# A change to a kernel

A Trainium2 kernel in raw Bass. Each change is traced through the code before it is run; then its result is given, and at the end why.

## The inputs

From the reference program:

~~~python
kernel_name = 'mk_decoder_postln_d1_seqx_r8_24f122'
~~~

The reference program's inputs, by name, type and shape:

~~~text
x: float32 [16, 128, 256]
ctx_512: float32 [16, 128, 64]
L0_attn_Wqkv_w: float32 [288, 256]
L0_attn_Wqkv_b: float32 [288]
L0_attn_out_w: float32 [256, 256]
L0_attn_out_b: float32 [256]
L0_ffn_gate_w: float32 [256, 8]
L0_ffn_base_gate_up: float32 [256, 1024]
L0_ffn_base_down: float32 [512, 256]
L0_ffn_expert_gate_up: float32 [8, 256, 1024]
L0_ffn_expert_down: float32 [8, 512, 256]
~~~

## The kernel

This version passes the check below. Parts that the changes do not touch are left out, as marked.

~~~python
from contextlib import ExitStack
import numpy as np
import concourse.bass as bass
from concourse import mybir
F32 = mybir.dt.float32
F32R = mybir.dt.float32r
BF16 = mybir.dt.bfloat16
ALU = mybir.AluOpType
ACT = mybir.ActivationFunctionType
AX = mybir.AxisListType
B, S, D = 16, 128, 256
HEADS, HD = 16, 16
XKV, XG, XD = 8, 4, 8
INNER, EXPERTS = 512, 8
P = 128
QKV = D + 2 * HD
# ... lines 17 to 22 left out
TILES = GROUP // P
# ... lines 24 to 26 left out
PE_ORDER = [
    ("s_proj", 0, 1), ("c_max", 2, 0), ("s_main", 0, 2), ("s_turn", 0, 3), ("c_max", 3, 0), ("s_res", 0, 1),
    ("c_sum", 1, -1), ("s_main", 1, 2), ("c_shift", 0, 0), ("c_sum", 2, -1), ("s_max", 0, 3), ("c_sum", 3, -1),
    ("c_main", 0, 0), ("c_out", 0, -1), ("s_sum", 0, 2), ("c_main", 1, 0), ("c_out", 1, -1), ("s_max", 1, 3),
    ("c_turn", 0, 1), ("c_main", 2, 0), ("s_out", 0, 2), ("c_max", 0, 1), ("s_qkv", 0, 4), ("s_sum", 1, 2),
# ... lines 32 to 46 stand in the diff
    ("s_max", 1, 3), ("c_res", 0, -1), ("s_den", 0, 2), ("c_stats", 0, -1), ("c_max", 0, 1), ("s_bias", 0, 4),
# ... lines 48 to 55 stand in the diff
]
DELTAS = [d for order in (PE_ORDER, ACT_ORDER, DVE_ORDER, POOL_ORDER, SP_ORDER) for _, _, d in order]
FIRST_STEP, LAST_STEP = -max(DELTAS), B - 1 - min(DELTAS)
# ... lines 59 to 61 left out
SCORE_USE = {"s_max": ("s_max_read", 2), "s_main": ("s_exp", 2), "c_max": ("c_max_read", 4), "c_main": ("c_exp", 4)}
PROB_USE = {"s_exp": ("s_summed", 2), "c_exp": ("c_summed", 4)}
SUM_USE = {"s_sum": ("s_sum_read", 2), "c_sum": ("c_sum_read", 2)}
MISC_USE = {
# ... lines 66 to 77 stand in the diff
        self.off, self.i, self.stride = off, i, stride
    def at(self, per, plus=0):
        v = per * self.off + plus
# ... lines 81 to 84 left out
    def odd(self):
# ... lines 86 to 89 left out
def wait(eng, sem, seq, per=1, upto=None):
    assert seq.i is None or seq.exists
    if seq.exists:
        eng.wait_ge(sem, seq.at(per, per if upto is None else upto))
class Ring:
# ... lines 95 to 99 left out
    def slot(self, stage, unit, seq, part=0):
        n = self._at(stage, unit, part)
        return ((seq.off - self.uses[n][3]) * len(self.uses) + n) % self.slots
    def wait_free(self, eng, sems, stage, unit, seq, part=0):
        n = self._at(stage, unit, part)
        at = (seq.off - self.uses[n][3]) * len(self.uses) + n
        while True:
# ... lines 107 to 113 left out
            if before.exists:
                eng.wait_ge(sems[name], before.at(per, upto))
                return
def rings():
    score, prob, summed, misc = [], [], [], []
    for stage, unit, delta in ACT_ORDER:
# ... lines 120 to 122 left out
    for stage, unit, delta in PE_ORDER:
# ... lines 124 to 129 left out
        for part, (name, per, upto) in enumerate(MISC_USE.get(stage, [])):
            misc.append((stage, unit, part, delta, name, per, unit + 1 if upto is None else upto))
    return Ring(2, score), Ring(4, prob), Ring(2, summed), Ring(2, misc)
def decoder_layer(nc, x, xT, ctx, ctxT, wqkvT, bqkv, woT, bo, gate_w, base_gu, base_down, exp_gu, exp_down, consts, out):
    with ExitStack() as both:
        def sb(name, shape, dt=F32, scope=both):
            return scope.enter_context(nc.sbuf_tensor(name, shape, dt))
# ... lines 137 to 152 left out
def load_net(eng, net, raw_gu, raw_down, loaded, gu, down):
    g = gu if net is None else gu[bass.ds(net, 1)].squeeze(0) if not isinstance(net, int) else gu[net]
    d = down if net is None else down[bass.ds(net, 1)].squeeze(0) if not isinstance(net, int) else down[net]
    eng.dma_start(raw_gu[:], g.rearrange("(k p) n -> p k n", p=P)).then_inc(loaded, 16)
    eng.dma_start(raw_down[:], d.rearrange("(k p) n -> p k n", p=P)).then_inc(loaded, 16)
def attention(nc, x, xT, ctx, ctxT, wqkvT, bqkv, woT, bo, consts, stream, ident, eps, base_gu, base_down,
# ... lines 159 to 161 left out
    score_ring, prob_ring, sum_ring, misc_ring = rings()
    with ExitStack() as scope:
        def sb(name, shape, dt=F32):
            return scope.enter_context(nc.sbuf_tensor(name, shape, dt))
        def two(name, shape, dt=F32):
            return [sb(f"{name}{p}", shape, dt) for p in range(2)]
        scores = scope.enter_context(nc.psum_tensor("scores", [P, 2, 1024], F32))
        sums = scope.enter_context(nc.psum_tensor("sums", [P, 2, 512], F32))
        misc = scope.enter_context(nc.psum_tensor("misc", [P, 2, 512], F32))
# ... lines 171 to 175 left out
        raw_wqkv, raw_wo = sb("raw_wqkv", [P, 2, QKV]), sb("raw_wo", [P, 2, D])
        wqkv_hi, wqkv_lo = sb("wqkv_hi", [P, 2, QKV], F32R), sb("wqkv_lo", [P, 2, QKV], F32R)
        wo_hi, wo_lo = sb("wo_hi", [P, 2, D], F32R), sb("wo_lo", [P, 2, D], F32R)
        b_qkv, b_o = sb("b_qkv", [P, QKV]), sb("b_o", [P, D])
        xT_in, x_in = two("xT_in", [P, 2, S]), two("x_in", [P, D])
        ctxT_in, ctx_in = two("ctxT_in", [96, 2, S]), two("ctx_in", [P, XKV * XD])
        xT_hi, xT_lo = two("xT_hi", [P, 2, S], F32R), two("xT_lo", [P, 2, S], F32R)
        x_bias = two("x_bias", [P, D])
        qkv = sb("qkv", [P, QKV])
# ... lines 185 to 195 stand in the diff
        rows_c = sb("rows_c", [P, 8, 96], F32R)
# ... lines 197 to 219 stand in the diff
        x_loaded = [scope.enter_context(nc.semaphore(f"x_loaded{p}")) for p in range(2)]
        ctx_loaded = [scope.enter_context(nc.semaphore(f"ctx_loaded{p}")) for p in range(2)]
        wo_loaded = scope.enter_context(nc.semaphore("wo_loaded"))
        def f32(ap):
            return ap.bitcast(F32)
        def run(eng, order, stages):
            def step(s, i=None):
                for stage, unit, delta in order:
                    seq = Seq(s + delta, i, UNROLL)
                    if seq.exists:
                        stages[stage](seq, unit)
            for s in range(FIRST_STEP, LOOP_FROM):
                step(s)
            with eng.Fori(0, LOOP_STEPS // UNROLL) as i:
                for u in range(UNROLL):
                    step(LOOP_FROM + u, i)
            for s in range(LOOP_FROM + LOOP_STEPS, LAST_STEP + 1):
                step(s)
# ... lines 238 to 255 stand in the diff
            sp.dma_start(raw_wqkv[:], wqkvT.rearrange("(k p) n -> p k n", p=P)).then_inc(sem["weights_loaded"], 16)
            sp.dma_start(cst[:], consts[:, 0:CONST_COLS - EXPERTS]).then_inc(sem["consts_loaded"], 16)
            sp.dma_start(b_qkv[:], bqkv.partition_broadcast(P)).then_inc(sem["weights_loaded"], 16)
# ... lines 259 to 261 left out
            def load_xT(seq, unit):
                tokens = bass.ds(seq.at(S), S)
                wait(sp, sem["xT_split"], seq.back(2))
                sp.dma_start(xT_in[seq.odd][:], xT.rearrange("(k p) t -> p k t", p=P)[:, :, tokens])\
                    .then_inc(xT_loaded[seq.odd], 16)
                if seq.i is None and seq.off == 0:
                    load_wo()
            def load_x(seq, unit):
                tokens = bass.ds(seq.at(S), S)
                wait(sp, sem["x_biased"], seq.back(2))
                sp.dma_start(x_in[seq.odd][:], x[tokens, :]).then_inc(x_loaded[seq.odd], 16)
            def load_ctx(seq, unit):
                tokens = bass.ds(seq.at(S), S)
                wait(sp, sem["ctx_k_lo"], seq.back(2))
                wait(sp, sem["ctx_v_set"], seq.back(2))
                sp.dma_start(ctxT_in[seq.odd][:], ctxT[:, :, tokens]).then_inc(ctx_loaded[seq.odd], 16)
                sp.dma_start(ctx_in[seq.odd][:], ctx[tokens, :]).then_inc(ctx_loaded[seq.odd], 16)
# ... lines 279 to 281 left out
                    sp.dma_start(raw_gate[:], gate_w.rearrange("(k p) n -> p k n", p=P)).then_inc(sem["gate_loaded"], 16)
                    sp.dma_start(descending[:], consts[:, CONST_COLS - EXPERTS:]).then_inc(sem["gate_loaded"], 16)
            run(sp, SP_ORDER, dict(load_xT=load_xT, load_x=load_x, load_ctx=load_ctx, load_base=load_base))
# ... lines 285 to 297 stand in the diff
                wait(pool, sem["xT_hi_set"], seq)
                pool.tensor_tensor(xT_lo[p][:], xT_in[p][:], f32(xT_hi[p][:]), ALU.subtract).then_inc(sem["xT_split"], 1)
# ... lines 300 to 309 stand in the diff
                if seq.i is None and seq.off == 0:
# ... lines 311 to 320 stand in the diff
                wait(pool, sem["c_main_full"], seq.back(2), 4)
                for a in range(2):
                    ins = pool.tensor_tensor(
# ... lines 324 to 335 stand in the diff
                k = seq.off % 2
                hi, lo, raw = ((gu_hi0[:, k, :], gu_lo0[:, k, :], raw_gu0[:, k, :]) if seq.off < 2 else
                               (down_hi0[:, 2 * k:2 * k + 2], down_lo0[:, 2 * k:2 * k + 2], raw_down0[:, 2 * k:2 * k + 2]))
                pool.wait_ge(raw_loaded[0], 32)
                pool.tensor_scalar(hi, raw, 1.0, None, ALU.mult).then_inc(sem["net0_hi"], 1)
                pool.wait_ge(sem["net0_hi"], seq.off + 1)
                low = pool.tensor_tensor(lo, raw, f32(hi), ALU.subtract)
                if k:
                    low.then_inc(gu_split if seq.off < 2 else down_split, 1)
                if seq.off == 3:
                    pool.wait_ge(sem["gate_loaded"], 32)
# ... lines 347 to 353 stand in the diff
                p = seq.odd
                wait_loaded(act, ctx_loaded, seq, 2)
                wait(act, sem["ctx_k_set"], seq.back(1))
                act.copy(k_split[:], ctxT_in[p][:]).then_inc(sem["ctx_k_hi"], 1)
            def c_values(seq, unit):
                p = seq.odd
# ... lines 360 to 366 stand in the diff
                wait(act, sem["s_qkv_full"], seq.back(2))
                act.copy(xT_hi[p][:], xT_in[p][:]).then_inc(sem["xT_hi_set"], 1)
                if seq.i is None and seq.off == 0:
                    act.wait_ge(wo_loaded, 32)
                    act.copy(wo_hi[:], raw_wo[:]).then_inc(sem["w_hi"], 1)
            def s_rows(seq, unit):
                p = seq.odd
                wait(act, sem["s_qkv_read"], seq)
                wait(act, sem["s_k_full"], seq.back(1))
                wait(act, sem["s_summed"], seq.back(2), 2)
                q = qkv[:, 0:D].rearrange("p (n c) -> p n c", c=32)
# ... lines 378 to 380 left out
                act.copy(v_s[p][:, :, 0:HD], qkv[:, D + HD:QKV].unsqueeze(1).broadcast_to([P, 2, HD])).then_inc(sem["s_rows_hi"], 1)
            def s_turn(seq, unit):
                wait(act, sem["s_main_full"], seq.back(2), 2)
                for u in range(2):
                    n = misc_ring.slot("s_turn", 0, seq, u)
                    wait(act, sem["s_q_full"], seq, 2, u + 1)
                    act.copy(q_s[seq.odd][0:96, 4 * u:4 * u + 4, :], misc[0:96, n, :].rearrange("p (n t) -> p n t", n=4))\
                        .then_inc(sem["s_q_read"], 1)
            def exp_unit(stage, scores_stage, unit, seq, per, scale, full, exped):
                n, m = score_ring.slot(scores_stage, unit, seq), prob_ring.slot(stage, unit, seq)
                wait(act, sem[full], seq, per, unit + 1)
                prob_ring.wait_free(act, sem, stage, unit, seq)
                act.activation(prob[:, m, :], scores[:, n, :], ACT.Exp, scale=scale).then_inc(sem[exped], 1)
            def s_exp(seq, unit):
# ... lines 395 to 404 stand in the diff
                wait(act, sem["s_out_full"], seq.back(1), 2, unit + 1)
                act.copy(sumT_s[:, unit, :], sums[:, n, :]).then_inc(sem["s_sum_read"], 1)
            def c_read(seq, a):
                n = sum_ring.slot("c_sum", 2 * a, seq)
                wait(act, sem["c_summed"], seq, 4, 2 * a + 2)
                wait(act, sem["c_out_full"], seq.back(1), 2, a + 1)
                act.copy(sumT_c[:, a, :], sums[:, n, :]).then_inc(sem["c_sum_read"], 1)
            def s_proj(seq, unit):
                n = misc_ring.slot("s_proj", 0, seq)
                wait(act, sem["s_ctx_full"], seq)
                wait(act, sem["s_res_full"], seq.back(1))
                act.copy(ctxT_hi[:], misc[:, n, 0:2 * S].rearrange("p (k t) -> p k t", k=2)).then_inc(sem["s_ctx_hi"], 1)
            def log(k, seq):
                wait(act, sem[f"{k}_mv"], seq)
                wait(act, sem[f"{k}_rsqrt0"], seq.back(1))
                act.activation(norm[k]["ln"][:], norm[k]["mv"][:, 1:2], ACT.Ln, bias=eps[:]).then_inc(sem[f"{k}_ln"], 1)
# ... lines 421 to 424 left out
            def s_log(seq, unit):
                log("s", seq)
            def s_rsqrt(seq, unit):
                rsqrt("s", seq)
            def c_log(seq, unit):
                log("c", seq)
            def c_rsqrt(seq, unit):
                rsqrt("c", seq)
            def c_rows(seq, unit):
                wait(act, sem["x1_set"], seq)
                wait(act, sem["c_q_full"], seq.back(1), 2)
# ... lines 436 to 440 left out
                ins.then_inc(sem["c_rows_hi"], 1)
            def c_turn(seq, unit):
                wait(act, sem["c_main_full"], seq.back(2), 4)
                for u in range(2):
                    n = misc_ring.slot("c_turn", 0, seq, u)
                    wait(act, sem["c_q_full"], seq, 2, u + 1)
                    act.copy(q_c[seq.odd][0:96, 4 * u:4 * u + 4, :], misc[0:96, n, :].rearrange("p (n t) -> p n t", n=4))\
                        .then_inc(sem["c_q_read"], 1)
            act.preload_act_table_set("natural_log_exp_and_others")
            act.wait_ge(sem["weights_loaded"], 32)
# ... lines 451 to 459 stand in the diff
            dve.memset(eps[:], EPS).then_inc(sem["tables"], 1)
            dve.wait_ge(sem["consts_loaded"], 16)
            dve.tensor_copy(ident_r[:], cst[:, 0:P]).then_inc(sem["tables"], 1)
            dve.wait_ge(sem["w_hi"], 1)
            dve.tensor_tensor(wqkv_lo[:], raw_wqkv[:], f32(wqkv_hi[:]), ALU.subtract).then_inc(sem["w_split"], 1)
            dve.tensor_copy(ident[:], cst[:, 0:P])
            dve.tensor_copy(ident_b[:], cst[:, 0:P])
            dve.tensor_copy(mask_qk[:], cst[:, P:2 * P].unsqueeze(1).broadcast_to([P, 4, P]))
            dve.tensor_copy(mask_kq[:], cst[:, 2 * P:3 * P].unsqueeze(1).broadcast_to([P, 4, P]))
            for p in range(2):
                dve.tensor_copy(k_s[p][96:128], blk_s[96:128].unsqueeze(2).broadcast_to([32, 2, S]))
                for a in range(2):
                    ins = dve.tensor_copy(k_c[p][96:128, a], blk_c[96:128].unsqueeze(2).broadcast_to([32, 4, S]))
            ins.then_inc(sem["tables"], 1)
            def s_bias(seq, unit):
                n = misc_ring.slot("s_qkv", 0, seq)
                wait(dve, sem["s_qkv_full"], seq)
# ... lines 477 to 491 stand in the diff
                wait(dve, sem["s_main_full"], seq.back(2), 2)
                dve.tensor_tensor(k_s[seq.odd][0:96], misc[0:96, n, 0:S].unsqueeze(1).broadcast_to([96, 2, S]),
                                  blk_s[0:96].unsqueeze(2).broadcast_to([96, 2, S]), ALU.mult).then_inc(sem["s_k_read"], 1)
            def row_max(stage, unit, seq, per, full, read, out_, shifted):
                n = score_ring.slot(stage, unit, seq)
# ... lines 497 to 499 left out
                dve.tensor_reduce(out_[:, 8 * unit:8 * unit + 8], scores[:, n, :].rearrange("p (h k) -> p h k", k=S),
                                  AX.X, ALU.max).then_inc(sem[read], 1)
            def s_max(seq, unit):
                row_max("s_max", unit, seq, 2, "s_max_full", "s_max_read", max_s, "s_shift_full")
            def c_max(seq, unit):
                row_max("c_max", unit, seq, 4, "c_max_full", "c_max_read", max_c, "c_shift_full")
            def shift_rows(stage, seq, q, neg, full, read):
                n = misc_ring.slot(stage, 0, seq)
                wait(dve, sem[full], seq)
                dve.tensor_tensor(q[seq.odd][96:128], misc[0:32, n, 0:S].unsqueeze(1).broadcast_to([32, 8, S]),
                                  neg.unsqueeze(2).broadcast_to([32, 8, S]), ALU.mult).then_inc(sem[read], 1)
            def s_shift(seq, unit):
                shift_rows("s_shift", seq, q_s, neg_s, "s_shift_full", "s_shift_read")
            def c_shift(seq, unit):
                shift_rows("c_shift", seq, q_c, neg_c, "c_shift_full", "c_shift_read")
            def s_den(seq, b):
                n = misc_ring.slot("s_out", b, seq)
# ... lines 517 to 533 stand in the diff
                dve.tensor_tensor(ctxT_lo[:], misc[:, n, 0:2 * S].rearrange("p (k t) -> p k t", k=2), f32(ctxT_hi[:]),
                                  ALU.subtract).then_inc(sem["s_ctx_read"], 1)
            def s_res(seq, unit):
                n = misc_ring.slot("s_res", 0, seq)
                wait(dve, sem["s_res_full"], seq)
                wait(dve, sem["x_biased"], seq)
                wait(dve, sem["x1_set"], seq.back(2))
                dve.tensor_tensor(pre1[seq.odd][:], misc[:, n, 0:D], x_bias[seq.odd][:], ALU.add).then_inc(sem["s_res_read"], 1)
            def s_stats(seq, unit):
                wait(dve, sem["s_res_read"], seq)
                stats("s", seq, pre1[seq.odd])
            def c_stats(seq, unit):
                wait(dve, sem["c_res"], seq)
# ... lines 547 to 552 left out
            def c_aggr(seq, unit):
# ... lines 554 to 561 left out
            def newton(k, seq, unit):
                r, t, mv, done = norm[k]["r"], norm[k]["t"], norm[k]["mv"], sem[f"{k}_newton"]
                if unit == 0:
                    wait(dve, sem[f"{k}_rsqrt0"], seq)
                    wait(dve, sem["x1_set" if k == "s" else "x2_set"], seq.back(1))
                    dve.tensor_scalar(t[:, 0:1], mv[:, 1:2], EPS, r[:], ALU.add, ALU.mult).then_inc(done, 1)
                elif unit == 1:
                    wait(dve, done, seq, 3, 1)
                    dve.tensor_scalar(t[:, 1:2], t[:, 0:1], r[:], -0.5, ALU.mult, ALU.mult).then_inc(done, 1)
                else:
                    wait(dve, done, seq, 3, 2)
                    dve.scalar_tensor_tensor(t[:, 2:3], t[:, 1:2], 1.5, r[:], ALU.add, ALU.mult).then_inc(done, 1)
# ... lines 574 to 577 left out
            def s_ln(seq, unit):
                wait(dve, sem["s_newton"], seq, 3)
                if seq.i is not None or seq.off >= UNROLL:
                    wait(dve, sem["c_res"], seq.back(UNROLL))
                dve.tensor_scalar(x1[seq.off % UNROLL][:], pre1[seq.odd][:], norm["s"]["mv"][:, 0:1], norm["s"]["t"][:, 2:3],
                                  ALU.subtract, ALU.mult).then_inc(sem["x1_set"], 1)
            def c_keys(seq, unit):
                p = seq.odd
                wait(dve, sem["ctx_k_hi"], seq)
                dve.tensor_tensor(k_split[64:96], ctxT_in[p][64:96], f32(k_split[64:96]), ALU.subtract).then_inc(sem["ctx_k_lo"], 1)
            def c_rows(seq, unit):
                wait(dve, sem["c_rows_hi"], seq)
                for a in range(2):
                    ins = dve.tensor_tensor(
                        rows_c[:, 4 * a:4 * a + 4, 32:64].rearrange("p g (j d) -> p g j d", j=4),
                        x1[seq.off % UNROLL][:, P * a:P * a + P].rearrange("p (j g d) -> p g j d", j=4, g=4),
                        f32(rows_c[:, 4 * a:4 * a + 4, 0:32]).rearrange("p g (j d) -> p g j d", j=4), ALU.subtract)
                ins.then_inc(sem["c_rows_lo"], 1)
            def c_den(seq, a):
                n = misc_ring.slot("c_out", a, seq)
# ... lines 598 to 610 stand in the diff
                wait(dve, sem["c_ctx"], seq, 2)
                wait(dve, sem["x1_set"], seq)
                wait(dve, sem["x2_set"], seq.back(2))
                dve.tensor_tensor(pre2[seq.odd][:], ctx_c[:], x1[seq.off % UNROLL][:], ALU.add).then_inc(sem["c_res"], 1)
            def c_ln(seq, unit):
                wait(dve, sem["c_newton"], seq, 3)
                dve.tensor_scalar(stream[:, bass.ds(seq.at(1), 1), :].squeeze(1), pre2[seq.odd][:], norm["c"]["mv"][:, 0:1],
# ... lines 618 to 624 stand in the diff
        @block.tensor
        def _(pe):
            def three(out_, a_hi, a_lo, w_hi, w_lo, first, last):
# ... lines 628 to 630 left out
            def s_qkv(seq, unit):
                p, n = seq.odd, misc_ring.slot("s_qkv", 0, seq)
                wait(pe, sem["xT_split"], seq)
                misc_ring.wait_free(pe, sem, "s_qkv", 0, seq)
                for k in range(2):
                    mm = three(misc[:, n, 0:QKV], xT_hi[p][:, k, :], xT_lo[p][:, k, :], wqkv_hi[:, k, :], wqkv_lo[:, k, :],
                               k == 0, k == 1)
                mm.then_inc(sem["s_qkv_full"], 1)
            def s_turn(seq, unit):
                wait(pe, sem["s_rows_lo"], seq)
                if seq.i is None and seq.off == 0:
                    pe.wait_ge(sem["tables"], 3)
                for u in range(2):
                    n = misc_ring.slot("s_turn", 0, seq, u)
                    misc_ring.wait_free(pe, sem, "s_turn", 0, seq, u)
                    for j in range(4):
                        mm = pe.transpose(misc[0:96, n, S * j:S * j + S].bitcast(F32R), rows_s[:, 4 * u + j, :], ident_r[:])
                    mm.then_inc(sem["s_q_full"], 1)
                n = misc_ring.slot("s_turn", 0, seq, 2)
                misc_ring.wait_free(pe, sem, "s_turn", 0, seq, 2)
                pe.transpose(misc[0:96, n, 0:S].bitcast(F32R), rows_s[:, 8, :], ident_r[:]).then_inc(sem["s_k_full"], 1)
            def s_max(seq, unit):
# ... lines 653 to 655 left out
                score_ring.wait_free(pe, sem, "s_max", unit, seq)
                for bank in range(2):
                    at = 512 * bank
                    pe.matmul(scores[:, n, at:at + 512], ident_b[:], mask_qk[:], start=True, stop=False)
                    for v in range(2):
                        mm = pe.matmul(scores[:, n, at + 256 * v:at + 256 * v + 256], q_s[p][0:96, 4 * unit + 2 * bank + v, :],
                                       k_s[p][0:96], start=False, stop=(v == 1))
                mm.then_inc(sem["s_max_full"], 1)
            def shift(stage, seq, maxima, read, per, full):
                n = misc_ring.slot(stage, 0, seq)
                wait(pe, sem[read], seq, per)
                misc_ring.wait_free(pe, sem, stage, 0, seq)
                pe.transpose(misc[0:32, n, 0:S], maxima[:], ident[:]).then_inc(sem[full], 1)
            def s_shift(seq, unit):
                shift("s_shift", seq, max_s, "s_max_read", 2, "s_shift_full")
            def c_shift(seq, unit):
                shift("c_shift", seq, max_c, "c_max_read", 4, "c_shift_full")
            def s_main(seq, b):
                p, n = seq.odd, score_ring.slot("s_main", b, seq)
                wait(pe, sem["s_shift_read"], seq)
                score_ring.wait_free(pe, sem, "s_main", b, seq)
                for bank in range(2):
                    at = 512 * bank
                    pe.matmul(scores[:, n, at:at + 512], ident_b[:], mask_kq[:], start=True, stop=False)
                    mm = pe.matmul(scores[:, n, at:at + 512], k_s[p][:, b, :], q_s[p][:, 4 * bank:4 * bank + 4, :],
                                   start=False, stop=True)
# ... lines 682 to 694 stand in the diff
                wait(pe, sem[read], seq, 2, unit + 1)
                misc_ring.wait_free(pe, sem, stage, unit, seq)
                for j in range(4):
                    mm = pe.transpose(misc[:, n, S * j:S * j + S], source[:, unit, S * j:S * j + S], ident[:])
                mm.then_inc(sem[full], 1)
            def s_out(seq, b):
                turn_sums("s_out", seq, b, sumT_s, "s_sum_read", "s_out_full")
            def c_out(seq, a):
                turn_sums("c_out", seq, a, sumT_c, "c_sum_read", "c_out_full")
            def s_proj(seq, unit):
                n = misc_ring.slot("s_proj", 0, seq)
                wait(pe, sem["s_ctx"], seq, 2)
                misc_ring.wait_free(pe, sem, "s_proj", 0, seq)
                for k in range(2):
                    mm = pe.transpose(misc[:, n, S * k:S * k + S], ctx_s[seq.odd][:, P * k:P * k + P], ident[:])
                mm.then_inc(sem["s_ctx_full"], 1)
            def s_res(seq, unit):
                n = misc_ring.slot("s_res", 0, seq)
                wait(pe, sem["s_ctx_read"], seq)
                if seq.i is None and seq.off == 0:
                    pe.wait_ge(sem["wo_split"], 1)
                misc_ring.wait_free(pe, sem, "s_res", 0, seq)
                for k in range(2):
                    mm = three(misc[:, n, 0:D], ctxT_hi[:, k, :], ctxT_lo[:, k, :], wo_hi[:, k, :], wo_lo[:, k, :],
                               k == 0, k == 1)
                mm.then_inc(sem["s_res_full"], 1)
            def c_turn(seq, unit):
                wait(pe, sem["c_rows_lo"], seq)
                for u in range(2):
                    n = misc_ring.slot("c_turn", 0, seq, u)
                    misc_ring.wait_free(pe, sem, "c_turn", 0, seq, u)
                    for j in range(4):
                        mm = pe.transpose(misc[0:96, n, S * j:S * j + S].bitcast(F32R), rows_c[:, 4 * u + j, :], ident_r[:])
                    mm.then_inc(sem["c_q_full"], 1)
            def c_max(seq, unit):
                p, n = seq.odd, score_ring.slot("c_max", unit, seq)
                wait(pe, sem["c_q_read"], seq, 2, unit // 2 + 1)
                wait(pe, sem["ctx_k_set"], seq)
                score_ring.wait_free(pe, sem, "c_max", unit, seq)
                for v in range(2):
                    mm = pe.matmul(scores[:, n, 512 * v:512 * v + 512], q_c[p][0:96, 2 * unit + v, :],
                                   k_c[p][0:96, unit // 2], start=True, stop=True)
                mm.then_inc(sem["c_max_full"], 1)
            def c_main(seq, unit):
                p, n, a = seq.odd, score_ring.slot("c_main", unit, seq), unit // 2
                wait(pe, sem["c_shift_read"], seq)
                score_ring.wait_free(pe, sem, "c_main", unit, seq)
                for v in range(2):
                    mm = pe.matmul(scores[:, n, 512 * v:512 * v + 512], k_c[p][:, a, 2 * (unit % 2) + v, :],
                                   q_c[p][:, 4 * a:4 * a + 4, :], start=True, stop=True)
                mm.then_inc(sem["c_main_full"], 1)
# ... lines 746 to 760 stand in the diff
                         s_proj=s_proj, s_res=s_res, c_turn=c_turn, c_max=c_max, c_shift=c_shift, c_main=c_main,
                         c_sum=c_sum, c_out=c_out))
def experts(nc, exp_gu, exp_down, stream, ident, eps, router, weights0, out):
    raw_gate, gate_hi, gate_lo, descending = router
    raw_gu0, raw_down0, gu_hi0, gu_lo0, down_hi0, down_lo0, raw_loaded, gu_split, down_split = weights0
    with ExitStack() as scope:
        def sb(name, shape, dt=F32):
            return scope.enter_context(nc.sbuf_tensor(name, shape, dt))
        inner = scope.enter_context(nc.psum_tensor("inner", [P, 4, 512], F32))
# ... lines 770 to 791 left out
        sem = {n: scope.enter_context(nc.semaphore("b_" + n)) for n in names}
        def f32(ap):
            return ap.bitcast(F32)
        def run(eng, net):
            net(Seq(0))
            with eng.Fori(0, EXPERTS // 2 - 1) as i:
                net(Seq(1, i))
                net(Seq(2, i))
            net(Seq(EXPERTS - 1))
            net(Seq(EXPERTS))
        def upto(eng, s, seq, per, plus):
            if seq.i is not None or per * seq.off + plus > 0:
                eng.wait_ge(s, seq.at(per, plus))
# ... lines 805 to 825 left out
        def _(pool):
            def split_next(seq, k):
# ... lines 828 to 834 left out
                pool.tensor_tensor(hi, raw, zeros[:, 0:1024] if k < 2 else zeros[:, 0:1024].rearrange("p (a b) -> p a b", b=D),
                                   ALU.add).then_inc(sem["w_hi"], 1)
# ... lines 837 to 840 left out
            def net(seq, last=False):
                for g in range(GROUPS):
                    for c in range(4):
                        upto(pool, sem["hidden_hi_set"], seq, 16, 4 * g + c + 1)
                        upto(pool, sem["y_full"], seq, 8, 2 * g - 2)
                        pool.tensor_tensor(hidden_lo[g % 2][:, c], hidden[g % 2][:, c], f32(hidden_hi[g % 2][:, c]),
                                           ALU.subtract).then_inc(sem["hidden_lo_set"], 1)
# ... lines 848 to 856 left out
        def _(act):
            def stream_high(g):
                act.wait_ge(sem["sT_full"], g + 1)
                act.copy(sT_hi[:, :, GROUP * g:GROUP * g + GROUP], y[:, g % 2]).then_inc(sem["sT_hi_set"], 1)
# ... lines 861 to 876 left out
            def high(seq, g, c):
                upto(act, sem["hidden_set"], seq, 16, 4 * g + c + 1)
                upto(act, sem["y_full"], seq, 8, 2 * g - 2)
                act.copy(hidden_hi[g % 2][:, c], hidden[g % 2][:, c]).then_inc(sem["hidden_hi_set"], 1)
# ... lines 881 to 997 left out
        def _(pe):
            def turn_stream(g):
# ... lines 1000 to 1002 left out
                for k in range(2):
                    for t in range(TILES):
                        mm = pe.transpose(y[:, g % 2, k, P * t:P * t + P], stream[:, TILES * g + t, P * k:P * k + P], ident[:])
                mm.then_inc(sem["sT_full"], 1)
            def router_logits(g):
# ... lines 1008 to 1010 left out
                for k in range(2):
                    pe.matmul(o, gate_hi[:, k, :], sT_hi[:, k, cols], start=(k == 0), stop=False)
                    pe.matmul(o, gate_lo[:, k, :], sT_hi[:, k, cols], start=False, stop=False)
                    mm = pe.matmul(o, gate_hi[:, k, :], sT_lo[:, k, cols], start=False, stop=(k == 1))
                mm.then_inc(sem["logits_full"], 1)
            def turn_logits():
                pe.wait_ge(sem["logits_read"], GROUPS)
                pe.wait_ge(sem["y_read"], 4)
                for t in range(B):
                    mm = pe.transpose(y[:, 1, 0, EXPERTS * t:EXPERTS * t + EXPERTS], logitsT[:, P * t:P * t + P],
# ... lines 1021 to 1024 left out
            def inner_products(seq, g):
# ... lines 1026 to 1029 left out
                for c in range(4):
                    upto(pe, sem["hidden_set"], seq, 16, 4 * g + c - 1)
                    for half in range(2):
                        bank = 2 * (c % 2) + half
                        at = slice(INNER * half + P * c, INNER * half + P * c + P)
                        for k in range(2):
                            pe.matmul(inner[:, bank, :], gu_hi[p][:, k, at], sT_hi[:, k, cols], start=(k == 0), stop=False)
                            pe.matmul(inner[:, bank, :], gu_hi[p][:, k, at], sT_lo[:, k, cols], start=False, stop=False)
                            mm = pe.matmul(inner[:, bank, :], gu_lo[p][:, k, at], sT_hi[:, k, cols], start=False, stop=(k == 1))
# ... lines 1039 to 1041 left out
            def outer_products(seq, g):
# ... lines 1043 to 1046 left out
                for bank in range(2):
# ... lines 1048 to 1050 left out
                    for v in range(2):
                        t = 2 * bank + v
                        for c in range(4):
# ... lines 1054 to 1058 left out
                            mm = pe.matmul(o, h_lo, down_hi[p][:, c, :], start=False, stop=(c == 3))
# ... lines 1060 to 1110 left out
~~~

## The check

Each version is built for the chip and then run in the instruction-level simulator with its race detector on. The run must end, and the outputs must be finite and agree with the reference within bounds. A version can fail by a data race, a semaphore race, a deadlock, NaN or inf, wrong values, a read of memory that it has not written, or a refusal by the build. The simulator fills memory that was never written with NaN and refuses most reads of bytes that still belong to an earlier tile.

## Change 1, to the kernel above

~~~diff
--- before.py
+++ after.py
@@ -32,15 +32,15 @@
     ("s_shift", 0, 3), ("c_main", 3, 0), ("s_out", 1, 2), ("c_max", 1, 1), ("c_sum", 0, 0),
 ]
 ACT_ORDER = [
-    ("s_proj", 0, 1), ("c_high", 2, -1), ("c_keys", 0, 1), ("s_turn", 0, 3), ("s_exp", 0, 2), ("c_log", 0, -2),
-    ("s_high", 0, 2), ("s_split", 0, 4), ("c_read", 0, -1), ("c_rsqrt", 0, -2), ("s_exp", 1, 2), ("s_log", 0, 1),
-    ("s_rsqrt", 0, 1), ("s_high", 1, 2), ("c_read", 1, -1), ("c_rows", 0, 1), ("c_exp", 0, 0), ("s_read", 0, 2),
-    ("c_exp", 1, 0), ("c_turn", 0, 1), ("c_high", 0, 0), ("c_exp", 2, 0), ("c_values", 0, 1), ("s_read", 1, 2),
-    ("c_high", 1, 0), ("c_exp", 3, 0), ("s_rows", 0, 4),
+    ("s_proj", 0, 1), ("c_keys", 0, 1), ("s_turn", 0, 3), ("s_exp", 0, 2), ("c_log", 0, -2),
+    ("s_split", 0, 4), ("c_read", 0, -1), ("c_rsqrt", 0, -2), ("s_exp", 1, 2), ("s_log", 0, 1),
+    ("s_rsqrt", 0, 1), ("c_read", 1, -1), ("c_rows", 0, 1), ("c_exp", 0, 0), ("s_read", 0, 2),
+    ("c_exp", 1, 0), ("c_turn", 0, 1), ("c_exp", 2, 0), ("c_values", 0, 1), ("s_read", 1, 2),
+    ("c_exp", 3, 0), ("s_rows", 0, 4),
 ]
 DVE_ORDER = [
     ("s_den", 1, 1), ("s_out", 0, 1), ("s_out", 1, 1), ("c_max", 1, 0), ("s_rows", 0, 3), ("s_proj", 0, 1),
-    ("c_max", 2, 0), ("c_aggr", 0, -2), ("c_keys", 0, 1), ("c_high", 3, -1), ("s_turn", 0, 3), ("c_max", 3, 0),
+    ("c_max", 2, 0), ("c_aggr", 0, -2), ("c_keys", 0, 1), ("s_turn", 0, 3), ("c_max", 3, 0),
     ("s_res", 0, 1), ("s_stats", 0, 1), ("s_aggr", 0, 1), ("c_newton", 0, -2), ("c_shift", 0, 0), ("s_newton", 0, 1),
     ("s_newton", 1, 1), ("c_newton", 1, -2), ("s_newton", 2, 1), ("c_newton", 2, -2), ("s_ln", 0, 1), ("s_max", 0, 3),
     ("c_ln", 0, -2), ("c_rows", 0, 1), ("c_den", 0, -1), ("c_den", 1, -1), ("c_out", 0, -1), ("c_out", 1, -1),
@@ -48,8 +48,7 @@
     ("s_shift", 0, 3),
 ]
 POOL_ORDER = [
-    ("s_low", 0, 2), ("s_split", 0, 4), ("c_keys", 0, 1), ("s_low", 1, 2), ("c_low", 0, 0), ("x_bias", 0, 2),
-    ("c_low", 1, 0), ("c_values", 0, 1), ("c_low", 2, 0), ("c_low", 3, 0), ("net0", 0, 4),
+    ("s_split", 0, 4), ("c_keys", 0, 1), ("x_bias", 0, 2), ("net0", 0, 4),
 ]
 SP_ORDER = [
     ("load_xT", 0, 4), ("load_ctx", 0, 2), ("load_base", 0, 2), ("load_x", 0, 2),
@@ -66,12 +65,12 @@
     "s_qkv": [("s_qkv_read", 1, 1)],
     "s_turn": [("s_q_read", 2, 1), ("s_q_read", 2, 2), ("s_k_read", 1, 1)],
     "s_shift": [("s_shift_read", 1, 1)],
-    "s_out": [("s_out_read", 2, None)],
+    "s_out": [("s_ctx", 2, None)],
     "s_proj": [("s_ctx_read", 1, 1)],
     "s_res": [("s_res_read", 1, 1)],
     "c_turn": [("c_q_read", 2, 1), ("c_q_read", 2, 2)],
     "c_shift": [("c_shift_read", 1, 1)],
-    "c_out": [("c_out_read", 2, None)],
+    "c_out": [("c_ctx", 2, None)],
 }
 class Seq:
     def __init__(self, off, i=None, stride=2):
@@ -185,11 +184,10 @@
         rows_s = sb("rows_s", [P, 9, 96], F32R)
         q_s = two("q_s", [P, 8, S], F32R)
         k_s = two("k_s", [P, 2, S], F32R)
-        v_s = two("v_s", [P, 2, 192], F32R)
+        v_s = two("v_s", [P, 2, 192])
         max_s = sb("max_s", [P, 32])
         sumT_s = sb("sumT_s", [P, 2, 512])
         rden_s = sb("rden_s", [P, 2, 8])
-        raw_s = sb("raw_s", [P, 2, 8, HD])
         ctx_s = two("ctx_s", [P, D])
         ctxT_hi, ctxT_lo = sb("ctxT_hi", [P, 2, S], F32R), sb("ctxT_lo", [P, 2, S], F32R)
         pre1, x1 = two("pre1_", [P, D]), [sb(f"x1_{p}", [P, D]) for p in range(UNROLL)]
@@ -197,23 +195,22 @@
         q_c = two("q_c", [P, 8, S], F32R)
         k_split = sb("k_split", [96, 2, S], F32R)
         k_c = two("k_c", [P, 2, 4, S], F32R)
-        v_c = two("v_c", [P, 2, 640], F32R)
+        v_c = two("v_c", [P, 2, 640])
         max_c = sb("max_c", [P, 32])
         sumT_c = sb("sumT_c", [P, 2, 512])
         rden_c = sb("rden_c", [P, 2, 16])
-        raw_c = sb("raw_c", [P, 2, 4, 4, XD])
         ctx_c = sb("ctx_c", [P, D])
         pre2 = two("pre2_", [P, D])
-        prob, prob_hi, prob_lo = sb("prob", [P, 4, 1024]), sb("prob_hi", [P, 4, 1024], F32R), sb("prob_lo", [P, 4, 1024], F32R)
+        prob = sb("prob", [P, 4, 1024])
         norm = {k: dict(stats=sb(f"stats_{k}", [P, 6]), mv=sb(f"mv_{k}", [P, 2]), ln=sb(f"ln_{k}", [P, 1]),
                         r=sb(f"r_{k}", [P, 1]), t=sb(f"t_{k}", [P, 3])) for k in "sc"}
         names = """consts_loaded gate_loaded weights_loaded w_hi w_split wo_split tables values_set
             xT_hi_set xT_split x_biased s_qkv_full s_qkv_read s_rows_hi s_rows_lo s_q_full s_q_read s_k_full s_k_read
-            s_max_full s_max_read s_shift_full s_shift_read s_main_full s_exp s_prob_hi s_prob_lo s_summed s_sum_read
-            s_out_full s_out_read s_ctx s_ctx_full s_ctx_hi s_ctx_read s_res_full s_res_read s_stats s_mv s_ln s_rsqrt0
+            s_max_full s_max_read s_shift_full s_shift_read s_main_full s_exp s_summed s_sum_read
+            s_out_full s_den_set s_ctx s_ctx_full s_ctx_hi s_ctx_read s_res_full s_res_read s_stats s_mv s_ln s_rsqrt0
             s_newton x1_set
-            ctx_k_hi ctx_k_lo ctx_k_set ctx_v_hi ctx_v_set c_rows_hi c_rows_lo c_q_full c_q_read c_max_full c_max_read c_shift_full
-            c_shift_read c_main_full c_exp c_prob_hi c_prob_hi3 c_prob_lo c_summed c_sum_read c_out_full c_out_read c_ctx c_res
+            ctx_k_hi ctx_k_lo ctx_k_set ctx_v_set c_rows_hi c_rows_lo c_q_full c_q_read c_max_full c_max_read c_shift_full
+            c_shift_read c_main_full c_exp c_summed c_sum_read c_out_full c_den_set c_ctx c_res
             c_stats c_mv c_ln c_rsqrt0 c_newton x2_set net0_hi""".split()
         sem = {n: scope.enter_context(nc.semaphore(n)) for n in names}
         xT_loaded = [scope.enter_context(nc.semaphore(f"xT_loaded{p}")) for p in range(2)]
@@ -238,18 +235,6 @@
         def wait_loaded(eng, sems, seq, loads=1):
             v = 16 * loads * (seq.off // 2 + 1)
             eng.wait_ge(sems[seq.odd], v if seq.i is None else seq.i * (8 * loads * seq.stride) + v)
-        def high_part(eng, k, seq, unit):
-            m = prob_ring.slot(f"{k}_exp", unit, seq)
-            wait(eng, sem[f"{k}_exp"], seq, {"s": 2, "c": 4}[k], unit + 1)
-            if (k, unit) == ("c", 3):
-                eng.tensor_copy(prob_hi[:, m, :], prob[:, m, :]).then_inc(sem["c_prob_hi3"], 1)
-            else:
-                eng.copy(prob_hi[:, m, :], prob[:, m, :]).then_inc(sem[f"{k}_prob_hi"], 1)
-        def wait_high(eng, k, seq, unit):
-            if (k, unit) == ("c", 3):
-                wait(eng, sem["c_prob_hi3"], seq)
-            else:
-                wait(eng, sem[f"{k}_prob_hi"], seq, {"s": 2, "c": 3}[k], unit + 1)
         block = scope.enter_context(nc.Block())
         @block.sync
         def _(sp):
@@ -285,13 +270,13 @@
         @block.gpsimd
         def _(pool):
             for p in range(2):
-                pool.memset(f32(v_s[p][:]), 0.0)
-                zero = pool.memset(f32(v_c[p][:]), 0.0)
+                pool.memset(v_s[p][:], 0.0)
+                zero = pool.memset(v_c[p][:], 0.0)
             zero.then_inc(sem["values_set"], 1)
             pool.wait_ge(sem["values_set"], 1)
             for p in range(2):
-                pool.memset(f32(v_s[p][:, :, HD:HD + 1]), 1.0)
-                one = pool.memset(f32(v_c[p][:].rearrange("p a (j s) -> p a j s", j=4)[:, :, :, XD:XD + 1]), 1.0)
+                pool.memset(v_s[p][:, :, HD:HD + 1], 1.0)
+                one = pool.memset(v_c[p][:].rearrange("p a (j s) -> p a j s", j=4)[:, :, :, XD:XD + 1], 1.0)
             one.then_inc(sem["values_set"], 1)
             def s_split(seq, unit):
                 p = seq.odd
@@ -300,10 +285,6 @@
                 if seq.i is None and seq.off == 0:
                     pool.wait_ge(sem["w_hi"], 2)
                     pool.tensor_tensor(wo_lo[:], raw_wo[:], f32(wo_hi[:]), ALU.subtract).then_inc(sem["wo_split"], 1)
-            def s_low(seq, unit):
-                n = prob_ring.slot("s_exp", unit, seq)
-                wait_high(pool, "s", seq, unit)
-                pool.tensor_tensor(prob_lo[:, n, :], prob[:, n, :], f32(prob_hi[:, n, :]), ALU.subtract).then_inc(sem["s_prob_lo"], 1)
             def bias(seq, unit):
                 p = seq.odd
                 wait_loaded(pool, x_loaded, seq)
@@ -311,10 +292,6 @@
                     pool.wait_ge(wo_loaded, 32)
                 wait(pool, sem["s_res_read"], seq.back(2))
                 pool.tensor_tensor(x_bias[p][:], x_in[p][:], b_o[:], ALU.add).then_inc(sem["x_biased"], 1)
-            def c_low(seq, unit):
-                n = prob_ring.slot("c_exp", unit, seq)
-                wait_high(pool, "c", seq, unit)
-                pool.tensor_tensor(prob_lo[:, n, :], prob[:, n, :], f32(prob_hi[:, n, :]), ALU.subtract).then_inc(sem["c_prob_lo"], 1)
             def c_keys(seq, unit):
                 p = seq.odd
                 wait(pool, sem["ctx_k_lo"], seq)
@@ -324,12 +301,6 @@
                         k_c[p][0:96, a], f32(k_split[:, a, :]).unsqueeze(1).broadcast_to([96, 4, S]),
                         blk_c[0:96].unsqueeze(2).broadcast_to([96, 4, S]), ALU.mult)
                 ins.then_inc(sem["ctx_k_set"], 1)
-            def c_values(seq, unit):
-                p = seq.odd
-                place = v_c[p][:].rearrange("p a (j s) -> p a j s", j=4)
-                wait(pool, sem["ctx_v_hi"], seq)
-                pool.tensor_tensor(place[:, :, :, XD + 1:2 * XD + 1], ctx_in[p][:].rearrange("p (a j d) -> p a j d", a=2, j=4),
-                                   f32(place[:, :, :, 0:XD]), ALU.subtract).then_inc(sem["ctx_v_set"], 1)
             def net0(seq, unit):
                 if seq.i is not None or seq.off >= 4:
                     return
@@ -347,7 +318,7 @@
                     pool.tensor_scalar(gate_hi[:], raw_gate[:], 1.0, None, ALU.mult).then_inc(sem["net0_hi"], 1)
                     pool.wait_ge(sem["net0_hi"], 5)
                     pool.tensor_tensor(gate_lo[:], raw_gate[:], f32(gate_hi[:]), ALU.subtract)
-            run(pool, POOL_ORDER, dict(s_split=s_split, net0=net0, x_bias=bias, s_low=s_low, c_low=c_low, c_keys=c_keys, c_values=c_values))
+            run(pool, POOL_ORDER, dict(s_split=s_split, net0=net0, x_bias=bias, c_keys=c_keys))
         @block.scalar
         def _(act):
             def c_keys(seq, unit):
@@ -360,7 +331,7 @@
                 wait_loaded(act, ctx_loaded, seq, 2)
                 wait(act, sem["c_summed"], seq.back(2), 4)
                 act.copy(v_c[p][:].rearrange("p a (j s) -> p a j s", j=4)[:, :, :, 0:XD],
-                         ctx_in[p][:].rearrange("p (a j d) -> p a j d", a=2, j=4)).then_inc(sem["ctx_v_hi"], 1)
+                         ctx_in[p][:].rearrange("p (a j d) -> p a j d", a=2, j=4)).then_inc(sem["ctx_v_set"], 1)
             def s_split(seq, unit):
                 p = seq.odd
                 wait_loaded(act, xT_loaded, seq)
@@ -395,10 +366,6 @@
                 exp_unit("s_exp", "s_main", unit, seq, 2, SCALE_S, "s_main_full", "s_exp")
             def c_exp(seq, unit):
                 exp_unit("c_exp", "c_main", unit, seq, 4, SCALE_X, "c_main_full", "c_exp")
-            def s_high(seq, unit):
-                high_part(act, "s", seq, unit)
-            def c_high(seq, unit):
-                high_part(act, "c", seq, unit)
             def s_read(seq, unit):
                 n = sum_ring.slot("s_sum", unit, seq)
                 wait(act, sem["s_summed"], seq, 2, unit + 1)
@@ -451,9 +418,9 @@
             act.copy(wqkv_hi[:], raw_wqkv[:]).then_inc(sem["w_hi"], 1)
             act.wait_ge(sem["tables"], 1)
             act.wait_ge(sem["values_set"], 2)
-            run(act, ACT_ORDER, dict(s_split=s_split, s_rows=s_rows, s_turn=s_turn, s_exp=s_exp, s_high=s_high, s_read=s_read,
+            run(act, ACT_ORDER, dict(s_split=s_split, s_rows=s_rows, s_turn=s_turn, s_exp=s_exp, s_read=s_read,
                                      s_proj=s_proj, s_log=s_log, s_rsqrt=s_rsqrt, c_keys=c_keys, c_values=c_values, c_rows=c_rows,
-                                     c_turn=c_turn, c_exp=c_exp, c_high=c_high, c_read=c_read, c_log=c_log, c_rsqrt=c_rsqrt))
+                                     c_turn=c_turn, c_exp=c_exp, c_read=c_read, c_log=c_log, c_rsqrt=c_rsqrt))
         @block.vector
         def _(dve):
             dve.memset(max_s[:], 0.0)
@@ -477,15 +444,13 @@
                 wait(dve, sem["s_rows_lo"], seq.back(1))
                 dve.tensor_tensor(qkv[:], misc[:, n, 0:QKV], b_qkv[:], ALU.add).then_inc(sem["s_qkv_read"], 1)
             def s_rows(seq, unit):
-                p = seq.odd
                 wait(dve, sem["s_rows_hi"], seq)
                 dve.tensor_tensor(rows_s[:, 0:8, 32:64], qkv[:, 0:D].rearrange("p (n c) -> p n c", c=32),
                                   f32(rows_s[:, 0:8, 0:32]), ALU.subtract)
                 dve.tensor_tensor(rows_s[:, 8, 64:96].rearrange("p (r d) -> p r d", d=HD),
                                   qkv[:, D:D + HD].unsqueeze(1).broadcast_to([P, 2, HD]),
-                                  f32(rows_s[:, 8, 0:32]).rearrange("p (r d) -> p r d", d=HD), ALU.subtract)
-                dve.tensor_tensor(v_s[p][:, :, HD + 1:2 * HD + 1], qkv[:, D + HD:QKV].unsqueeze(1).broadcast_to([P, 2, HD]),
-                                  f32(v_s[p][:, :, 0:HD]), ALU.subtract).then_inc(sem["s_rows_lo"], 1)
+                                  f32(rows_s[:, 8, 0:32]).rearrange("p (r d) -> p r d", d=HD), ALU.subtract)\
+                    .then_inc(sem["s_rows_lo"], 1)
             def s_turn(seq, unit):
                 n = misc_ring.slot("s_turn", 0, seq, 2)
                 wait(dve, sem["s_k_full"], seq)
@@ -517,17 +482,16 @@
                 part = misc[:, n, :].rearrange("p (i h s) -> p i h s", i=4, h=2)
                 wait(dve, sem["s_out_full"], seq, 2, b + 1)
                 wait(dve, sem["s_ctx"], seq.back(1), 2, b + 1)
-                dve.reciprocal(rden_s[:, b, :].rearrange("p (h i) -> p i h", h=2), part[:, :, :, HD:HD + 1].squeeze(3))
-                both_parts = part[:, :, :, 0:2 * (HD + 1)].rearrange("p i h (two d) -> p i h d two", two=2)[:, :, :, 0:HD, :]
-                dve.tensor_reduce(raw_s[:, b].rearrange("p (h i) d -> p i h d", h=2), both_parts, AX.X, ALU.add)\
-                    .then_inc(sem["s_out_read"], 1)
+                dve.reciprocal(rden_s[:, b, :].rearrange("p (h i) -> p i h", h=2), part[:, :, :, HD:HD + 1].squeeze(3))\
+                    .then_inc(sem["s_den_set"], 1)
             def s_out(seq, b):
-                wait(dve, sem["s_out_read"], seq, 2, b + 1)
+                n = misc_ring.slot("s_out", b, seq)
+                part = misc[:, n, :].rearrange("p (i h s) -> p h i s", i=4, h=2)
+                wait(dve, sem["s_den_set"], seq, 2, b + 1)
                 wait(dve, sem["s_ctx_full"], seq.back(2))
-                dve.tensor_tensor(ctx_s[seq.odd][:].rearrange("p (n b d) -> p n b d", b=2, d=HD)[:, :, b, :], raw_s[:, b],
-                                  rden_s[:, b, :].unsqueeze(2).broadcast_to([P, 8, HD]), ALU.mult).then_inc(sem["s_ctx"], 1)
-            def c_high(seq, unit):
-                high_part(dve, "c", seq, unit)
+                dve.tensor_tensor(ctx_s[seq.odd][:].rearrange("p (h i b d) -> p h i b d", h=2, b=2, d=HD)[:, :, :, b, :],
+                                  part[:, :, :, 0:HD], rden_s[:, b, :].rearrange("p (h i) -> p h i", h=2).unsqueeze(3)
+                                  .broadcast_to([P, 2, 4, HD]), ALU.mult).then_inc(sem["s_ctx"], 1)
             def s_proj(seq, unit):
                 n = misc_ring.slot("s_proj", 0, seq)
                 wait(dve, sem["s_ctx_hi"], seq)
@@ -598,13 +562,14 @@
                 part = misc[:, n, :].rearrange("p (g j s) -> p g j s", g=4, j=4)
                 wait(dve, sem["c_out_full"], seq, 2, a + 1)
                 wait(dve, sem["c_ctx"], seq.back(1), 2, a + 1)
-                dve.reciprocal(rden_c[:, a, :].rearrange("p (g j) -> p g j", g=4), part[:, :, :, XD:XD + 1].squeeze(3))
-                both_parts = part[:, :, :, 0:2 * (XD + 1)].rearrange("p g j (two d) -> p g j d two", two=2)[:, :, :, 0:XD, :]
-                dve.tensor_reduce(raw_c[:, a], both_parts, AX.X, ALU.add).then_inc(sem["c_out_read"], 1)
+                dve.reciprocal(rden_c[:, a, :].rearrange("p (g j) -> p g j", g=4), part[:, :, :, XD:XD + 1].squeeze(3))\
+                    .then_inc(sem["c_den_set"], 1)
             def c_out(seq, a):
-                wait(dve, sem["c_out_read"], seq, 2, a + 1)
+                n = misc_ring.slot("c_out", a, seq)
+                part = misc[:, n, :].rearrange("p (g j s) -> p g j s", g=4, j=4)
+                wait(dve, sem["c_den_set"], seq, 2, a + 1)
                 wait(dve, sem["c_res"], seq.back(1))
-                dve.tensor_tensor(ctx_c[:, P * a:P * a + P].rearrange("p (j g d) -> p g j d", j=4, g=4), raw_c[:, a],
+                dve.tensor_tensor(ctx_c[:, P * a:P * a + P].rearrange("p (j g d) -> p g j d", j=4, g=4), part[:, :, :, 0:XD],
                                   rden_c[:, a, :].rearrange("p (g j) -> p g j", g=4).unsqueeze(3).broadcast_to([P, 4, 4, XD]),
                                   ALU.mult).then_inc(sem["c_ctx"], 1)
             def c_res(seq, unit):
@@ -618,7 +583,7 @@
                                   norm["c"]["t"][:, 2:3], ALU.subtract, ALU.mult).then_inc(sem["x2_set"], 1)
             dve.wait_ge(sem["values_set"], 2)
             dve.wait_ge(sem["weights_loaded"], 32)
-            run(dve, DVE_ORDER, dict(c_high=c_high, s_bias=s_bias, s_rows=s_rows, s_turn=s_turn, s_max=s_max, s_shift=s_shift, s_out=s_out,
+            run(dve, DVE_ORDER, dict(s_bias=s_bias, s_rows=s_rows, s_turn=s_turn, s_max=s_max, s_shift=s_shift, s_out=s_out,
                                      s_proj=s_proj, s_res=s_res, s_ln=s_ln, c_keys=c_keys, c_rows=c_rows, c_max=c_max,
                                      c_shift=c_shift, c_out=c_out, c_res=c_res, c_ln=c_ln, s_den=s_den, c_den=c_den, s_stats=s_stats,
                                      c_stats=c_stats, s_aggr=s_aggr, c_aggr=c_aggr, s_newton=s_newton, c_newton=c_newton))
@@ -682,13 +647,12 @@
                 mm.then_inc(sem["s_main_full"], 1)
             def s_sum(seq, b):
                 p, n, m = seq.odd, sum_ring.slot("s_sum", b, seq), prob_ring.slot("s_exp", b, seq)
-                wait(pe, sem["s_prob_lo"], seq, 2, b + 1)
+                wait(pe, sem["s_exp"], seq, 2, b + 1)
+                wait(pe, sem["s_rows_hi"], seq)
                 sum_ring.wait_free(pe, sem, "s_sum", b, seq)
                 v = v_s[p][:].rearrange("p h s -> p (h s)")
                 for h in range(2):
-                    w = v[:, P * h:P * h + P]
-                    pe.matmul(sums[:, n, :], w, prob_hi[:, m, 512 * h:512 * h + 512], start=(h == 0), stop=False)
-                    mm = pe.matmul(sums[:, n, :], w, prob_lo[:, m, 512 * h:512 * h + 512], start=False, stop=(h == 1))
+                    mm = pe.matmul(sums[:, n, :], v[:, P * h:P * h + P], prob[:, m, 512 * h:512 * h + 512], start=(h == 0), stop=(h == 1))
                 mm.then_inc(sem["s_summed"], 1)
             def turn_sums(stage, seq, unit, source, read, full):
                 n = misc_ring.slot(stage, unit, seq)
@@ -746,15 +710,14 @@
             def c_sum(seq, unit):
                 p, a, m = seq.odd, unit // 2, prob_ring.slot("c_exp", unit, seq)
                 n = sum_ring.slot("c_sum", 2 * a, seq)
-                wait(pe, sem["c_prob_lo"], seq, 4, unit + 1)
+                wait(pe, sem["c_exp"], seq, 4, unit + 1)
                 wait(pe, sem["ctx_v_set"], seq)
                 if unit % 2 == 0:
                     sum_ring.wait_free(pe, sem, "c_sum", unit, seq)
                 for v in range(2):
                     j = 2 * (unit % 2) + v
-                    w = v_c[p][:, a, P * j:P * j + P]
-                    pe.matmul(sums[:, n, :], w, prob_hi[:, m, 512 * v:512 * v + 512], start=(j == 0), stop=False)
-                    mm = pe.matmul(sums[:, n, :], w, prob_lo[:, m, 512 * v:512 * v + 512], start=False, stop=(j == 3))
+                    mm = pe.matmul(sums[:, n, :], v_c[p][:, a, P * j:P * j + P], prob[:, m, 512 * v:512 * v + 512],
+                                   start=(j == 0), stop=(j == 3))
                 mm.then_inc(sem["c_summed"], 1)
             pe.wait_ge(sem["w_split"], 1)
             run(pe, PE_ORDER, dict(s_qkv=s_qkv, s_turn=s_turn, s_max=s_max, s_shift=s_shift, s_main=s_main, s_sum=s_sum, s_out=s_out,
~~~

### Trace

**1. Hunks in order.**
- Orders: ACT loses `s_high` and `c_high`; DVE loses `c_high` unit 3; POOL loses `s_low`, `c_low` and `c_values`. PE_ORDER is untouched.
- `MISC_USE`: `s_out` slots are freed by `s_ctx` instead of `s_out_read`, and `c_out` slots by `c_ctx` instead of `c_out_read`.
- Buffers: `v_s` and `v_c` become F32; `raw_s`, `raw_c`, `prob_hi` and `prob_lo` go.
- Semaphores: `*_prob_hi`, `*_prob_lo`, `c_prob_hi3`, `ctx_v_hi` and `*_out_read` go; `s_den_set` and `c_den_set` arrive.
- Helpers `high_part` and `wait_high` go. The Pool memsets lose their `f32()` wrapper.
- Pool `c_values` goes; ACT `c_values` now increments `ctx_v_set`.
- DVE `s_rows` loses its write of the v low part; `s_rows_lo` moves to the preceding instruction.
- DVE `s_den` and `c_den` only compute the reciprocal; `s_out` and `c_out` now read `misc` in PSUM.
- PE `s_sum` and `c_sum` make one fp32 matmul per half from `prob`, waiting on `s_exp` (plus `s_rows_hi`) or `c_exp`.

**2. Value rows.** Who writes `v_s` before `s_sum` reads it? Pool memsets zeros and then ones, ending in `values_set` 2. ACT waits `act.wait_ge(sem["values_set"], 2)`, then copies columns 0:HD with `.then_inc(sem["s_rows_hi"], 1)`. PE waits `wait(pe, sem["s_rows_hi"], seq)`. The former low columns stay zero. The reuse side has `wait(act, sem["s_summed"], seq.back(2), 2)`. For `v_c`, `ctx_v_set` now comes from the ACT copy, PE waits on it, and ACT waits on `c_summed` of back(2). `load_ctx` waits on the same `ctx_v_set`, which covers ACT's read of `ctx_in`. These accesses are ordered.

**3. Probabilities.** `exp_unit` writes `prob[:, m, :]` after `prob_ring.wait_free`, whose table names `s_summed` and `c_summed`. The only reader is now PE, whose matmul increments them. `wait(pe, sem["s_exp"], seq, 2, b + 1)` matches two increments per seq; `c_exp` matches four. Both matmul operands are fp32. Start flags: `s_sum` starts at h == 0 and stops at h == 1; `c_sum` starts at j == 0 and stops at j == 3 across two units. One group per bank holds.

**4. Shapes of the moved DVE reads.** In `s_out`, the output view `(h i b d)` has 2·4·2·16 = 256, and slicing b gives [P,2,4,16]. `part[:, :, :, 0:HD]` from `p h i s` is [P,2,4,16], and the broadcast reciprocal is [P,2,4,16]. The old head index n = h·4+i agrees. In `c_out` all three are [P,4,4,8]. Each instruction has a single PSUM tensor input, which the Trainium skill's PSUM page allows for VectorE. Nothing here is illegal.

**5. Ring positions of `misc`.** The release moves from the den stage to the out stage, so can PE still get its slots? Walk PE_ORDER for stages in `MISC_USE`: `s_proj` 0; `s_turn` 1, 2, 3; `s_res` 4; `c_shift` 5; `c_out` unit 0 at 6, unit 1 at 7; `c_turn` 8, 9; `s_out` unit 0 at 10; `s_qkv` 11; `s_shift` 12; `s_out` unit 1 at 13. That is 14 uses per step over `Ring(2, misc)`, so parity is stable from step to step. Position 12 (`s_shift`) takes slot 0, whose previous user is position 10, `s_out` unit 0 of the same step.

**6. The c pair first.** `c_turn` part 0 (position 8) needs position 6 freed, that is `c_ctx` from DVE `c_out` unit 0. DVE runs `c_den` 0, `c_den` 1, `c_out` 0, `c_out` 1. `c_den` 1 needs PE `c_out` unit 1, at position 7, issued ahead of `c_turn`. No cycle arises from this pair.

**7. The s pair.** The step deltas are `s_out` 2 and `s_shift` 3 on PE; on DVE, `s_den` 0 has delta 2, `s_den` 1 and both `s_out` units have delta 1. FIRST_STEP is −4.

Step −4: only delta-4 stages exist. Step −3: PE `s_shift` works for seq 0; `s_out` would be seq −1, which does not exist, so its slot needs no release from it.

Step −2: `s_out` is seq 0 and `s_shift` is seq 1. PE issues `s_out` unit 0 into slot 0, then `s_qkv` seq 2, then reaches `s_shift` seq 1. `misc_ring.wait_free(pe, sem, stage, 0, seq)` finds the earlier user seq 0, which exists, with `("s_ctx", 2, None)`, giving upto = 0 + 1. PE therefore waits `s_ctx` ≥ 1.

**8. Who raises `s_ctx` to 1?** Only DVE `s_out` does. With `("s_out", 0, 1)` it handles seq 0 in step −1, behind `("s_den", 1, 1)` at the head of that step. `s_den` unit 1 waits `wait(dve, sem["s_out_full"], seq, 2, b + 1)`, that is ≥ 2. The second increment comes from PE `s_out` unit 1 at position 13, which lies after the blocked `s_shift` in PE's stream. PE waits for DVE, and DVE waits for PE.

There is also a shorter loop. DVE's step −2 ends with `("s_shift", 0, 3)`, seq 1, which waits `s_shift_full` ≥ 2. That increment is the transpose PE is holding back, so DVE never reaches step −1 at all.

**9. Could anything break the cycle?** Each engine's stream follows its order list through `run`, and a wait stalls what follows. Before the change, `s_den` unit 0 in step −2 (`("s_den", 0, 2)`, printed ahead of DVE's `s_shift`) incremented `s_out_read` and freed the slot in time. Now that instruction increments only `s_den_set`, which the ring does not consult. The omitted body of `wait_free` is not needed in detail: its printed end waits `sems[name]` at `before.at(per, upto)` for an existing earlier user. No timing avoids the block.

**10. Weighing.** Value rows, probability reads, accumulation flags and operand shapes hold. The faults found are the two closed loops in the prologue, both from the release of the `s_out` slot moving to `s_ctx`, certain on every schedule and met before any output is written. The forecast is a hang in step −2, with PE at `s_shift` for seq 1 waiting on `s_ctx` and DVE at its own `s_shift` waiting on `s_shift_full`.

Verdict before the run: it deadlocks (chance of passing: 3 in 100).

### Result

The version deadlocked.

~~~text
DeadlockException: Deadlock detected!
simulate(): machine quiescent with 28 timeline(s) still parked — deadlock:
  core 0 I-1507: parked on SemWait { wait: SyncWait { sync_type: semaphore, id: 125, ant_name: Some("s_shift_full"), wait_mode: sem_ge_imm, wait_value: Some(2), wait_reg: None }, receive_overhead_ns: 7 }
  core 0 I-263: parked on SemWait { wait: SyncWait { sync_type: semaphore, id: 112, ant_name: Some("xT_hi_set"), wait_mode: sem_ge_imm, wait_value: Some(4), wait_reg: None }, receive_overhead_ns: 35 }
[cut]
~~~

## Trying a fix

Step 8's shorter loop is the fault: the parked wait for `s_shift_full` at 2 is DVE's `s_shift` for seq 1. The repair must raise `s_ctx` before that wait, so unit 0 of DVE's `s_out` takes delta 2, directly behind `s_den` unit 0, where the old release stood.

~~~diff
--- before.py
+++ after.py
@@ -40,10 +40,10 @@
 ]
 DVE_ORDER = [
-    ("s_den", 1, 1), ("s_out", 0, 1), ("s_out", 1, 1), ("c_max", 1, 0), ("s_rows", 0, 3), ("s_proj", 0, 1),
+    ("s_den", 1, 1), ("s_out", 1, 1), ("c_max", 1, 0), ("s_rows", 0, 3), ("s_proj", 0, 1),
     ("c_max", 2, 0), ("c_aggr", 0, -2), ("c_keys", 0, 1), ("s_turn", 0, 3), ("c_max", 3, 0),
     ("s_res", 0, 1), ("s_stats", 0, 1), ("s_aggr", 0, 1), ("c_newton", 0, -2), ("c_shift", 0, 0), ("s_newton", 0, 1),
     ("s_newton", 1, 1), ("c_newton", 1, -2), ("s_newton", 2, 1), ("c_newton", 2, -2), ("s_ln", 0, 1), ("s_max", 0, 3),
     ("c_ln", 0, -2), ("c_rows", 0, 1), ("c_den", 0, -1), ("c_den", 1, -1), ("c_out", 0, -1), ("c_out", 1, -1),
-    ("s_max", 1, 3), ("c_res", 0, -1), ("s_den", 0, 2), ("c_stats", 0, -1), ("c_max", 0, 1), ("s_bias", 0, 4),
+    ("s_max", 1, 3), ("c_res", 0, -1), ("s_den", 0, 2), ("s_out", 0, 2), ("c_stats", 0, -1), ("c_max", 0, 1), ("s_bias", 0, 4),
     ("s_shift", 0, 3),
 ]
~~~

In step s, `s_out` unit 0 for seq s+2 needs `s_ctx_full` of seq s, which PE raised in step s-1, so PE's `s_shift` gets its slot. `s_ctx` still counts unit 0 then unit 1 of each seq, and unit 1 frees its slot at DVE's next head, before `s_turn` needs it. The c pair already runs in time. The remaining risk is a race or a value fault that the deadlock hid; none is visible in the printed lines. Chance of passing: 88 in 100.

The patched version passed the check.

The pass confirms that the `s_out` slot is now freed before `s_shift` needs it, and in the simulator no race or wrong value shows up behind the deadlock; the patched version was not run on a chip. The patch cures the fault and keeps all of the change. It gives up the deferral of `s_out` unit 0 to the next step. By the printed lines, any place in `DVE_ORDER` between `s_den` unit 0 and `s_shift` would also serve.

## Why change 1 failed

The rule that decides it is in the code: each engine's stream follows its list, and a wait holds all that follows. A release must therefore not stand, in its engine's list, behind a wait that the slot's next user, or an instruction behind that user in its own engine's list, has to satisfy.

Before the change, `s_den` unit 0 gave the release through `s_out_read`, ahead of that wait. A chip would hang too (not run); the Trainium skill's hang guide lists unsatisfiable semaphore waits as a cause.

The trace in hindsight. Steps 7 and 8 decided it, and both hold. The recount agrees: 14 `misc` uses per step, positions 10 and 12 sharing slot 0, FIRST_STEP -4. Step 9 leaned on the left-out middle of `wait_free`, and the result bears it out. Step 8's longer loop, through `s_den` unit 1, also stands in the printed order, and the same move of `s_out` unit 0 removes it. The pass of the patched version settles, for the simulator only, the doubts closed in steps 2 to 4 and 6, since those lines are the same there.

To carry over. When a ring slot's release moves to a later stage, find the next user of that slot in the producer's order and check that the releasing engine reaches the new stage before any wait that depends on that user, starting with the first step in which both exist.
